# A change to a kernel

A Trainium2 kernel in raw Bass. Each change is traced through the code before it is run; then its result is given, and at the end why.

## The inputs

From the reference program:

~~~python
kernel_name = 'mk_hybrid_d1_jaxref_r8_a47c65'
~~~

The reference program's inputs, by name, type and shape:

~~~text
L0_attn_a_hidden_states: float32 [2, 512, 256]
L0_attn_a_w_qkv: float32 [768, 256]
L0_attn_a_b_qkv: float32 [768]
L0_attn_a_w_out: float32 [256, 256]
L0_attn_a_b_out: float32 [256]
L0_attn_b_q_kernel: float32 [16, 256, 128]
L0_attn_b_kv_kernel: float32 [2, 8, 256, 128]
L0_attn_b_out_kernel: float32 [16, 128, 256]
L0_attn_b_q_norm_scale: float32 [128]
L0_attn_b_k_norm_scale: float32 [128]
L0_ffn_wg_router: float32 [32, 256]
L0_ffn_w_gate: float32 [32, 256, 176]
L0_ffn_w_up: float32 [32, 256, 176]
L0_ffn_w_down: float32 [32, 176, 256]
L0_ffn_ws_gate: float32 [256, 352]
L0_ffn_ws_up: float32 [256, 352]
L0_ffn_ws_down: float32 [352, 256]
~~~

## The kernel

This version passes the check below. Parts that the changes do not touch are left out, as marked.

~~~python
from contextlib import ExitStack
import concourse.bass as bass
import numpy as np
from concourse import mybir
ALU = mybir.AluOpType
ACT = mybir.ActivationFunctionType
F32 = mybir.dt.float32
F32R = mybir.dt.float32r
BF16 = mybir.dt.bfloat16
I32 = mybir.dt.int32
U16 = mybir.dt.uint16
U32 = mybir.dt.uint32
X = mybir.AxisListType.X
P = 128
D = 256
DC = D // P
TOK = 1024
TILES = TOK // P
BATCHES = 2
BT = TILES // BATCHES
SEQ = BT * P
E = 32
TOP_K = 6
F_EXP = 176
F_SH = 352
CAP = 2 * (TOK * TOP_K // E)
SLOTS = E * CAP
ST = 2
MAIN = ST * P
assert CAP == MAIN + P
MOST_FULL = min(E, (TOK * TOP_K) // (MAIN + 1))
ROW = 296
# ... lines 33 to 35 left out
ROUNDS = (MOST_FULL + 7) // 8
F_HALF = F_EXP // 2
GU = 2 * F_EXP
F_TAIL = P // 2
F_MAIN = F_EXP - F_TAIL
assert F_HALF < F_MAIN <= P and F_TAIL < F_MAIN
RING = 3
OUTS = 4
# ... lines 44 to 51 left out
HD = 128
# ... lines 53 to 56 left out
CH = 4
# ... lines 58 to 73 left out
    def __init__(self, engine, sem, base=0):
        self.engine, self.sem, self.base, self.n = engine, sem, base, 0
# ... lines 76 to 80 left out
def program(nc, x_in, w_qkv_a, b_qkv_a, w_out_a, b_out_a, w_qkv_b, w_out_b, q_scale, k_scale, w_router,
            w_shared, w_gate_up, w_down, identity_in, before_in, rope_in, mask_in, slot_rows, expert_out, out):
    with ExitStack() as ctx:
        token_rows = nc.dram_tensor("token_rows", (SLOTS, ROW), F32, kind="Internal").ap()
# ... lines 85 to 91 left out
        x_tok = sb("x_tok", [P, TILES, D])
# ... lines 93 to 99 left out
        before = sb("before", [P, 2, P], BF16)
# ... lines 101 to 118 left out
        pool_turn = sb("pool_turn", [P, 1])
# ... lines 120 to 143 left out
        assert at <= OVER
# ... lines 145 to 150 left out
        qkT, at = part(at, 2 * DC, SEQ)
        v_a, at = part(at, BT, D)
        p_a, at = part(at, 2, SEQ)
        pT_a, at = part(at, BT, SEQ)
        ctxT, at = part(at, DC, SEQ)
        b_out_sb, at = part(at, D)
        at = 9728
        route, at = part(at, 6, TILES, E)
        gated, at = part(at, 2, SEQ)
        hid, at = part(at, 2, SEQ)
        yT, at = part(at, DC, TOK)
        rows_out = yT.rearrange("p c n -> p (c n)").rearrange("p (k m d) -> p k m d", k=OUTS, m=ST)
        odd_sums = yT.rearrange("p c n -> p (c n)").rearrange("p (i d) -> p i d", i=TILES)
        rows_in, at = part(at, 2, ST, ROW)
        third_raw, at = part(at, DC * GU + 2 * D)
        gates, at = part(at, E + 1, ST)
# ... lines 167 to 173 stand in the diff
        zeros = over[:, OVER - ZERO:OVER]
        picked = sb("picked", [P, TILES, E], BF16)
        expert_ids = sb("expert_ids", [P, E])
        fuller = sb("fuller", [P, 2, E])
        full_top = sb("full_top", [P, 8 * ROUNDS])
        full_ids = sb("full_ids", [P, 8 * ROUNDS], I32)
        full_count = sb("full_count", [P, 1], I32)
        top_ids = sb("top_ids", [P, TILES, 8], U32)
        slot_ids = sb("slot_ids", [P, TILES, TOP_K], U32)
        row_ids = sb("row_ids", [P, E + 1, ST], U32)
        unfilled = sb("unfilled", [P, E, ST + 1])
        third_id = sb("third_id", [P, 1], U32)
        slot_of = sb("slot_of", [P, ST + 1])
        bank = [ctx.enter_context(nc.psum_tensor(f"bank{k}", [P, 512], F32)) for k in range(8)]
# ... lines 188 to 199 left out
        all_added = sem("all_added")
        sums_loaded = [sem(f"sums_loaded{b}") for b in range(BATCHES)]
        def phase(prefix, names):
            return {n: sem(f"{prefix}_{n}") for n in names.split()}
# ... lines 204 to 223 left out
        def split(t, n):
            return t.rearrange("p (c n) -> p c n", c=n)
# ... lines 226 to 243 left out
        def normalising(steps, first, ready, place=BT, n=BT):
            tiles = [x_tok[:, bass.ds(first + i, 1), :].rearrange("p o d -> p (o d)") for i in range(n)]
# ... lines 246 to 254 left out
            for i in range(n):
                yield nc.vector.tensor_scalar(xn[:, place + i, 0:D], tiles[i], mean_var[:, i, 0:1],
                                              row_rstd[:, 0, i:i + 1], ALU.subtract, ALU.mult).then_inc(ready, 1)
# ... lines 258 to 285 left out
        (we_hi, we_lo), at = places(2, at, DC * GU)
# ... lines 287 to 300 left out
        def natural(weights):
            by_half = weights[:, 0:DC * GU].rearrange("p (c k n) -> p c k n", c=DC, k=2)
            return by_half[:, :, :, 0:F_MAIN], by_half[:, :, :, F_MAIN:F_EXP]
        def sorted_parts(weights):
            return [t.rearrange("p (c k n) -> p c k n", c=DC, k=2)
                    for t in (weights[:, 0:2 * DC * F_MAIN], weights[:, 2 * DC * F_MAIN:DC * GU])]
        def down_pieces(w, of):
            more = F_MAIN - F_HALF
            return ((w[0:F_HALF, 0:D], of[:, 0:D]), (w[F_HALF:F_MAIN, 0:D], of[0:more, D:2 * D]),
                    (w[0:F_TAIL, D:2 * D], of[more:F_HALF, D:2 * D]))
        def shared_loads(sp, s, first=0, end=SHT):
            for j in range(first, end):
                if j >= 2:
                    sp.wait_ge(s["whi"], j - 1)
                    sp.wait_ge(s["wlo"], j - 1)
                sp.dma_start(raw[:, j % 2, 0:SW], w_shared[j]).then_inc((s["raw0"], s["raw1"])[j % 2], 16)
        rows_of = token_rows.rearrange("(e r) d -> e r d", r=CAP)
        def expert_traffic(sp, layer, sums):
# ... lines 319 to 323 left out
            def gate_up(e):
                if e >= RING:
                    sp.wait_ge(s["ewlo"], e - RING + 1)
                elif e < 2:
                    sp.wait_ge(s["wlo"], e + 2)
                sp.dma_start(weights_in[e % RING][:, 0:DC * GU], w_gate_up[e]).then_inc(gus[e % RING], 16)
            def down(e):
                if e >= RING:
                    sp.wait_ge(s["dn_mm"], e - RING + 1)
# ... lines 333 to 335 left out
                for to, of in down_pieces(w, w_down[e]):
                    sp.dma_start(to, of).then_inc(dns[e % RING], 16)
            def rows(e):
                if e >= 2:
                    sp.wait_ge(s["t_mm"], e - 1)
                    sp.wait_ge(s["taken"], e - 1)
                sp.dma_start(rows_in[:, e % 2].rearrange("p m d -> p (m d)"), row_view[e]).then_inc(ins[e % 2], 16)
            for e in range(2):
                gate_up(e)
                down(e)
            if layer == 0:
                sp.wait_ge(cleared, CLEARED)
            gate_up(2)
            down(2)
            sp.wait_ge(sent, 16 * TILES * TOP_K * (layer + 1))
# ... lines 351 to 353 left out
            sp.dma_start(sums[0][0:TOK, :].rearrange("(i p) d -> p i d", p=P), x_tok[:, :, :]) \
                .then_inc(x_stored, 16)
            for e in range(2, 4):
                rows(e)
                gate_up(e + 1)
            for e in range(4, E + 1):
                if e < E:
                    rows(e)
                if e + 1 < E:
                    gate_up(e + 1)
# ... lines 364 to 376 stand in the diff
            sp.dma_start(x_tok[:, 0:BT, :], xv[0]).then_inc(x_loaded, 16)
            sp.dma_start(identity[:, :], identity_in).then_inc(x_loaded, 16)
            sp.dma_start(w_raw_a[:, :, :], w_qkv_a.rearrange("(c p) n -> p c n", p=P)).then_inc(wa_loaded, 16)
            sp.dma_start(b_qkv_sb[:, :], b_qkv_a).then_inc(wa_loaded, 16)
            sp.dma_start(x_tok[:, BT:TILES, :], xv[1]).then_inc(const_loaded, 16)
            sp.dma_start(w_out_a_sb[:, :, :], w_out_a.rearrange("(c p) n -> p c n", p=P)) \
                .then_inc(wo_a_loaded, 16)
            sp.dma_start(b_out_sb, b_out_a.partition_broadcast(P)).then_inc(wo_a_loaded, 16)
            sp.dma_start(before[:, :, :].bitcast(U16), before_in).then_inc(const_loaded, 16)
            sp.dma_start(mask[:, :, :], mask_in).then_inc(const_loaded, 16)
# ... lines 387 to 392 left out
            none = zeros[:, 0:TOK * D // P]
            for _, odd in (sums_0, sums_1):
                sp.dma_start(odd[0:TOK, :].rearrange("(p m) d -> p (m d)", p=P), none).then_inc(cleared, 16)
            sp.dma_start(w_out_b_sb[:, :, :], w_out_b.rearrange("n p d -> p n d")).then_inc(wb_loaded, 16)
            shared_loads(sp, f[0], end=2)
            sp.wait_ge(a["x"], 2 * BATCHES)
# ... lines 399 to 409 left out
            sp.wait_ge(f[1]["routed"], PLACES)
# ... lines 411 to 414 left out
            for b in range(BATCHES):
                sp.wait_ge(x_summed, BATCHES + b + 1)
                sp.dma_start(out[b * SEQ:(b + 1) * SEQ, :].rearrange("(i p) d -> p i d", p=P),
                             x_tok[:, BT * b:BT * (b + 1), :]).then_inc(x_stored, 16)
            sp.wait_ge(x_stored, 16 * (2 + BATCHES))
        def attention_a_pe(pe):
            pe.wait_ge(x_loaded, 32)
            with pe.Fori(0, BATCHES) as b:
                pe.wait_ge(a["xn"], BT * b + BT)
                transpose_batch(a["xnT"])
                pe.wait_ge(a["whi"], 1)
# ... lines 426 to 476 left out
        def count_earlier(pe, s, k):
            first, n = s.groups[k]
            pe.wait_ge(s["routed"], PICKS + PLACES * k)
            for i in range(first, first + n):
                to = s.counts_in[k][:, (i - first) * E:(i - first + 1) * E]
# ... lines 482 to 489 left out
        def logits_by_token(pe, s, k):
            first, n = s.groups[k]
# ... lines 492 to 497 left out
        def turn_pair(pe, s, k):
            first, n = s.groups[k]
            to = bank[k + 1]
# ... lines 501 to 505 left out
        def route_pe(pe, s, first_xn):
            pe.wait_ge(const_loaded, 64)
            pe.wait_ge(a["wlo"], 2)
            for hb in range(BATCHES):
                if hb == 0:
                    pe.wait_ge(first_xn, BT * (BATCHES + 1))
# ... lines 512 to 532 left out
        def ffn_pe(pe, layer):
# ... lines 534 to 536 left out
            def up(j, h):
                u = 2 * j + h
                tok = slice(h * SEQ, (h + 1) * SEQ)
                if h == 0:
                    pe.wait_ge(s["whi"], j + 1)
                    pe.wait_ge(s["wlo"], j + 1)
                if u == 1 and layer == 0:
                    pe.wait_ge(s["routed"], LOGITS + PLACES)
# ... lines 545 to 580 left out
            for u in range(1, 2 * SHT):
                up(u // 2, u % 2)
                if layer and u == 2:
                    pe.wait_ge(s["routed"], LOGITS + 2 * PLACES)
# ... lines 585 to 598 left out
            def turn_rows(e):
                pe.wait_ge((s["in0"], s["in1"])[e % 2], 16 * (e // 2) + 16)
                if e < 2:
                    pe.wait_ge(s["x"], TILES // 2)
                else:
                    pe.wait_ge(s["tlo"], e - 1)
                for c in range(DC):
                    for m in range(ST):
                        last = nc.tensor.transpose(bank[e % 2][:, c * MAIN + m * P:c * MAIN + (m + 1) * P],
                                                   rows_in[:, e % 2, m, c * P:(c + 1) * P], identity[:, :])
                last.then_inc(s["t_mm"], 1)
# ... lines 610 to 615 left out
            def gate_up(e):
                par = e % 2
                pe.wait_ge(s["whi"], e + SHT + 1)
                pe.wait_ge(s["ewlo"], e + 1)
                pe.wait_ge(s["thi"], e + 1)
                pe.wait_ge(s["tlo"], e + 1)
                if e >= 2:
                    pe.wait_ge(s["h"], e - 1)
                hidden_part(bank[2 + par][0:F_MAIN, 0:MAIN], par, 0, MAIN)
                hidden_part(bank[2 + par][:, MAIN:2 * MAIN], par, 2, MAIN).then_inc(s["eg_mm"], 1)
                hidden_part(bank[4 + par][0:F_MAIN, 0:MAIN], par, 1, MAIN).then_inc(s["eu_mm"], 1)
            def down_rows(e):
                par = e % 2
                w = weights_in[e % RING][:, DC * GU:]
                pe.wait_ge((s["dn0"], s["dn1"], s["dn2"])[e % RING], 48 * (e // RING) + 48)
                if e == 0:
                    pe.wait_ge(s["zeroed"], 2)
                pe.wait_ge(s["h"], e + 1)
                if e >= 2:
                    pe.wait_ge(s["copied"], ST * (e - 1))
                for m in range(ST):
                    of = slice(m * D, (m + 1) * D)
                    x = slice(m * P, (m + 1) * P)
                    nc.tensor.matmul(bank[6 + par][:, of], h_sb[0:F_MAIN, par, x], w[0:F_MAIN, 0:D], start=True, stop=False)
                    x = slice(MAIN + m * P, MAIN + (m + 1) * P)
                    last = nc.tensor.matmul(bank[6 + par][:, of], h_sb[0:F_MAIN, par, x], w[0:F_MAIN, D:2 * D],
                                            start=False, stop=True)
# ... lines 643 to 654 stand in the diff
                for c in range(DC):
# ... lines 656 to 673 stand in the diff
                w = weights_in[0][:, DC * GU:]
# ... lines 675 to 680 stand in the diff
            pe.wait_ge(bb["wlo"], 2 * DC)
            pe.wait_ge(wb_loaded, 32)
            def batch_transposes(b):
                pe.wait_ge(bb["xn"], BT * b + BT)
                if b:
                    pe.wait_ge(bb["v"], K_CHUNKS * BT * b)
                transpose_batch(bb["xnT"])
            s = f[1]
            def turn_first():
                pe.wait_ge(bb["xn"], BT * (BATCHES + 1))
# ... lines 691 to 709 left out
            def project(t, c):
                n = CHUNKS * t + c
                if t == TILES - 1:
                    if c < DC:
                        pe.wait_ge(s["turned"], c + 1)
                    elif c == 2:
                        pe.wait_ge(s["routed"], LOGITS)
# ... lines 717 to 733 left out
            def transposed(t, m):
# ... lines 735 to 744 left out
                last.then_inc(bb["t_mm"], 1)
# ... lines 746 to 796 left out
            for t in range(TILES):
                more = t + 1 < TILES
# ... lines 799 to 843 left out
        def attention_a_act(act):
            act.wait_ge(wa_loaded, 32)
            nc.scalar.activation(wa_hi, w_raw_a, ACT.Copy).then_inc(a["whi"], 1)
            act.wait_ge(const_loaded, 64)
            nc.scalar.activation(wr_hi[:, :, :], w_raw_router, ACT.Copy).then_inc(a["whi"], 1)
            with act.Fori(0, BATCHES) as b:
                for c in range(DC):
                    act.wait_ge(a["xnT"], DC * b + c + 1)
                    nc.scalar.activation(xT_hi[:, c, 0:SEQ], bank[c][:, :], ACT.Copy).then_inc(a["xhi"], 1)
# ... lines 853 to 856 left out
                def exponentials(q):
# ... lines 858 to 860 left out
                    nc.scalar.activation(p_a[:, q % 2, :], bank[SCORE_BANKS[q]][:, :], ACT.Exp, bias=nb[:, q, 0:1],
                                         scale=1.0 / 16.0, accum_out=lsum[:, q, 0:1]).then_inc(a["exp"], 1)
                def copy_probs(q):
                    act.wait_ge(a["pt_mm"], BT * b + q + 1)
                    nc.scalar.activation(pT_a[:, :, q * P:(q + 1) * P], split(bank[2 + q % 2][:, :], BT),
                                         ACT.Copy).then_inc(a["pt"], 1)
# ... lines 867 to 875 left out
        def shared_weights_act(act, s, j):
# ... lines 877 to 879 left out
            nc.scalar.activation(wf_hi[:, j % 2, :], raw[:, j % 2, 0:SW], ACT.Copy).then_inc(s["whi"], 1)
        def route_exponentials(act, s, k):
            act.wait_ge(s["routed"], LOGITS + PLACES * k)
            nc.scalar.activation(s.routes[k][:, 1], s.routes[k][:, 0], ACT.Exp).then_inc(routed_exp, 1)
        def round_pair(act, s, k):
            first, n = s.groups[k]
# ... lines 886 to 888 left out
        def ffn_act(act, layer):
            s = f[layer]
            def split_tokens(hb):
# ... lines 892 to 896 left out
                nc.scalar.activation(hid[:, hb, :], bank[6 + hb][:, :], ACT.Copy).then_inc(s["logitT"], 1)
# ... lines 898 to 906 left out
            for u in range(2 * SHT):
# ... lines 908 to 911 left out
                nc.scalar.activation(gated[:, h, :], bank[4 + 3 * h][:, :], ACT.Silu).then_inc(s["silu"], 1)
# ... lines 913 to 917 left out
                nc.scalar.activation(h_hi[:, h, :], hid[:, h, :], ACT.Copy).then_inc(s["hhi"], 1)
# ... lines 919 to 922 left out
            for h in range(2):
                act.wait_ge(s["d_mm"], s.earlier["d_mm"] + 2 * (SHT - 1) + h + 1)
                nc.scalar.activation(yT[:, 0, h * SEQ:(h + 1) * SEQ], bank[2 * h][:, :], ACT.Copy) \
                    .then_inc(s["y0"], 1)
            def split_gate_up(e):
                act.wait_ge((s["gu0"], s["gu1"], s["gu2"])[e % RING], 16 * (e // RING) + 16)
                if e >= 2:
                    act.wait_ge(s["eu_mm"], e - 1)
                for to, of in zip(sorted_parts(we_hi[:, e % 2]), natural(weights_in[e % RING])):
                    last = nc.scalar.activation(to, of, ACT.Copy)
                last.then_inc(s["whi"], 1)
            def split_rows(e):
                act.wait_ge(s["t_mm"], e + 1)
                if e >= 2:
                    act.wait_ge(s["eu_mm"], e - 1)
                nc.scalar.activation(xe_hi[:, e % 2, :], bank[e % 2][:, :], ACT.Copy).then_inc(s["thi"], 1)
            def silu(e):
                act.wait_ge(s["eg_mm"], e + 1)
                if e == 0:
                    act.wait_ge(x_stored, 16 * (layer + 1))
                if e >= 2:
                    act.wait_ge(s["h"], e - 1)
                nc.scalar.activation(gate_sb[:, e % 2, :], bank[2 + e % 2][:, :], ACT.Silu).then_inc(s["gate"], 1)
            def copy_result(e):
                par = e % 2
                act.wait_ge(s["dn_mm"], e + 1)
                act.wait_ge(s["taken"], e + 1)
                if e >= OUTS:
                    act.wait_ge((s["out0"], s["out1"])[par], 16 * ST * ((e - OUTS) // 2 + 1))
                for m in range(ST):
                    nc.scalar.activation(rows_out[:, e % OUTS, m, :], bank[6 + par][:, m * D:(m + 1) * D], ACT.Copy,
                                         scale=gates[:, e, m:m + 1]).then_inc(s["copied"], 1)
            split_gate_up(0)
            split_gate_up(1)
            split_rows(0)
            split_rows(1)
            for e in range(E):
                if e >= 2:
                    copy_result(e - 2)
                silu(e)
# ... lines 963 to 970 stand in the diff
                for to, of in zip(sorted_parts(we_hi[:, 0]), natural(landed)):
                    last = nc.scalar.activation(to, of, ACT.Copy)
                last.then_inc(s["whi"], 1)
            def more_rows(j):
                act.wait_ge(s["t_mm"], j + (E + 1))
                both = split(xe_hi[:, 0, :], DC)
                nc.scalar.activation(both[:, :, 0:P], split(bank[0][:, :], DC)[:, :, 0:P], ACT.Copy) \
                    .then_inc(s["thi"], 1)
            def more_down(j):
# ... lines 980 to 1008 stand in the diff
        def attention_b_act(act):
            act.wait_ge(wb_loaded, 32)
            w_raw = split(w_raw_b, DC)
            for c in range(DC):
                nc.scalar.activation(halves[:, 0, c * WB:(c + 1) * WB], w_raw[:, c, 0:WB], ACT.Copy) \
                    .then_inc(bb["whi"], 1)
                nc.scalar.activation(wb(0, c, CHUNKS - 1), w_raw[:, c, WB:QKV_B], ACT.Copy).then_inc(bb["whi"], 1)
            KQ = K_CHUNKS + Q_CHUNKS
            def round_rows(b):
                for c in range(DC):
                    act.wait_ge(bb["xnT"], DC * b + c + 1)
                    nc.scalar.activation(xT_hi[:, c, 0:SEQ], bank[c][:, :], ACT.Copy).then_inc(bb["xhi"], 1)
            def square(t, c):
                act.wait_ge(bb["proj"], CHUNKS * t + c + 1)
                src = bank[c % 2][:, :]
                if c < KQ:
# ... lines 1025 to 1027 left out
                    for h in range(CH):
                        of = slice(h * HD, (h + 1) * HD)
# ... lines 1030 to 1032 left out
                else:
                    k = (c - KQ) * CH * HD
                    nc.scalar.activation(v_b[:, t % 3, k:k + CH * HD], src, ACT.Copy).then_inc(bb["v"], 1)
            def copy_transposed(t, m):
                c = T_ORDER[m]
                act.wait_ge(bb["t_mm"], KQ * t + m + 1)
# ... lines 1039 to 1042 left out
                nc.scalar.activation(dst, split(bank[2][:, :], CH), ACT.Copy).then_inc(bb["t"], 1)
            def exponentials(t, g):
# ... lines 1045 to 1049 left out
                for h in range(2):
                    last = nc.scalar.activation(p_b[:, n % 2, h, keys], s_b[:, n % 2, h, keys], ACT.Exp,
                                                bias=nb[:, n % 4, h:h + 1],
                                                scale=rqs[:, t % 2, 2 * g + h:2 * g + h + 1],
                                                accum_out=lsum[:, n % 4, h:h + 1])
                last.then_inc(bb["exp"], 1)
            def copy_probs(t, g):
# ... lines 1057 to 1061 left out
                nc.scalar.activation(pT_b[:, n % 2, k, :], split(bank[3][:, :], 2)[:, k, :],
                                     ACT.Copy).then_inc(bb["pt"], 1)
            def copy_encoded(t, g):
# ... lines 1065 to 1067 left out
                nc.scalar.activation(encT[:, 2 * g:2 * g + 2, :], split(bank[7][:, 0:D], 2),
                                     ACT.Copy).then_inc(bb["e"], 1)
# ... lines 1070 to 1076 left out
            for t in range(TILES):
                more = t + 1 < TILES
                for g in range(NKV):
                    if g == 0 and more and (t + 1) % BT == 0:
                        round_rows((t + 1) // BT)
                    if g == 0 and t == TILES - 2:
                        for c in range(DC):
                            act.wait_ge(s["xnT"], c + 1)
                            nc.scalar.activation(early_xT[:, c, :], bank[c][:, :], ACT.Copy).then_inc(s["turned"], 1)
# ... lines 1086 to 1122 left out
        def attention_a_dve(dve):
            dve.wait_ge(x_loaded, 32)
            normalise(Steps(dve, a["step"]), 0, a["xn"])
            dve.wait_ge(a["whi"], 1)
            nc.vector.tensor_tensor(wa_lo, w_raw_a, wa_hi.bitcast(F32), ALU.subtract).then_inc(a["wlo"], 1)
            dve.wait_ge(const_loaded, 64)
            dve.wait_ge(a["whi"], 2)
            nc.vector.tensor_tensor(wr_lo[:, :, :], w_raw_router, wr_hi[:, :, :].bitcast(F32), ALU.subtract) \
                .then_inc(a["wlo"], 1)
            with dve.Fori(0, BATCHES) as b:
# ... lines 1133 to 1160 left out
                for k in range(2):
                    dve.wait_ge(a["o_mm"], 2 * b + k + 1)
                    xt = x_tok[:, bass.ds(BT * b + 2 * k, 2), :]
                    nc.vector.tensor_tensor(xt, xt, split(bank[6 + k][:, :], 2), ALU.add).then_inc(a["x"], 1)
                assert steps.n == STEPS_A, steps.n
        def add_sums(dve, layer, b):
            dve.wait_ge(sums_loaded[b], 32 * (layer + 1))
            xt = x_tok[:, BT * b:BT * (b + 1), :]
            nc.vector.tensor_tensor(xt, xt, odd_sums[:, BT * b:BT * (b + 1), :], ALU.add).then_inc(x_summed, 1)
        def shared_weights_dve(s, j):
            nc.vector.wait_ge(s["whi"], j + 1)
            nc.vector.tensor_tensor(wf_lo[:, j % 2, :], raw[:, j % 2, 0:SW],
                                    wf_hi[:, j % 2, :].bitcast(F32), ALU.subtract).then_inc(s["wlo"], 1)
        def rest_of_pair(dve, s, k):
            first, n = s.groups[k]
# ... lines 1176 to 1179 left out
        def choosing(dve, s, steps, k):
            first, n = s.groups[k]
            tiles = range(first, first + n)
# ... lines 1183 to 1212 left out
            yield nc.vector.tensor_tensor(picked[:, of, :], r[:, 3], r[:, 4], ALU.add).then_inc(s["routed"], 1)
# ... lines 1214 to 1223 left out
            yield nc.vector.tensor_tensor(xn[:, place:place + n, D:ID], r[:, 2], spread(small[:, 2, of], E),
                                          ALU.mult).then_inc(s["routed"], 1)
        def placing(dve, s, steps, k):
            first, n = s.groups[k]
# ... lines 1228 to 1234 left out
            yield nc.vector.tensor_tensor(r[:, 5], before_me, r[:, 4], ALU.add).then_inc(s["counted"], 1)
# ... lines 1236 to 1245 left out
            yield nc.vector.scalar_tensor_tensor(slot_ids[:, of, :], slots, -1.0, nowhere, ALU.add, ALU.add) \
                .then_inc(s["routed"], 1)
# ... lines 1248 to 1250 left out
        def ffn_dve(dve, layer, between=None):
# ... lines 1252 to 1276 left out
            if layer == 0:
                split_tokens(0)
                dve.wait_ge(a["x"], 2 * BATCHES)
# ... lines 1280 to 1330 left out
            nc.vector.memset(turn[:, :], 0.0).then_inc(s["routed"], 1)
# ... lines 1332 to 1340 left out
            for k in range(TILES // 2):
                dve.wait_ge(s["yt_mm"], s.earlier["yt_mm"] + k + 1)
                xt = x_tok[:, 2 * k:2 * k + 2, :]
                nc.vector.tensor_tensor(xt, xt, split(bank[4 + k][:, :], 2), ALU.add).then_inc(s["x"], 1)
            def split_rows(e):
                if e >= 2:
                    dve.wait_ge(s["eu_mm"], e - 1)
# ... lines 1348 to 1350 left out
            def take(e):
# ... lines 1352 to 1354 left out
                nc.vector.tensor_tensor(row_ids[:, e, :], rows_in[:, par, :, ID], unfilled[:, e, 0:ST],
                                        ALU.max).then_inc(s["taken"], 1)
            def hidden(e):
                par = e % 2
                dve.wait_ge(s["gate"], e + 1)
                dve.wait_ge(s["eu_mm"], e + 1)
                if e >= 2:
                    dve.wait_ge(s["dn_mm"], e - 1)
                if e == 0:
                    dve.wait_ge(s["zeroed"], 2)
                nc.vector.tensor_tensor(h_sb[0:F_MAIN, par, 0:MAIN], gate_sb[0:F_MAIN, par, 0:MAIN],
                                        bank[4 + par][0:F_MAIN, 0:MAIN], ALU.mult)
                nc.vector.tensor_tensor(h_sb[0:F_TAIL, par, MAIN:2 * MAIN], gate_sb[0:F_TAIL, par, MAIN:2 * MAIN],
                                        bank[2 + par][F_TAIL:P, MAIN:2 * MAIN], ALU.mult).then_inc(s["h"], 1)
            def split_gate_up(e):
                dve.wait_ge(s["whi"], e + SHT + 1)
                if e >= 2:
                    dve.wait_ge(s["eu_mm"], e - 1)
                for to, of, hi in zip(sorted_parts(we_lo[:, e % 2]), natural(weights_in[e % RING]),
                                      sorted_parts(we_hi[:, e % 2])):
                    last = nc.vector.tensor_tensor(to, of, hi.bitcast(F32), ALU.subtract)
                last.then_inc(s["ewlo"], 1)
            split_gate_up(0)
            split_gate_up(1)
            for e in range(2):
                split_rows(e)
                take(e)
            for e in range(E):
                hidden(e)
                if e + 2 < E:
# ... lines 1385 to 1391 stand in the diff
                    last = nc.vector.tensor_tensor(to, of, hi.bitcast(F32), ALU.subtract)
                last.then_inc(s["ewlo"], 1)
            def more_rows(j):
                dve.wait_ge(s["thi"], j + (E + 1))
# ... lines 1396 to 1424 stand in the diff
                add_sums(dve, layer, b)
        def split_weights_b(c):
            w_raw = split(w_raw_b, DC)
            nc.vector.wait_ge(bb["whi"], 2 * c + 2)
            part_hi = halves[:, 0, c * WB:(c + 1) * WB]
            nc.vector.tensor_tensor(halves[:, 1, c * WB:(c + 1) * WB], w_raw[:, c, 0:WB],
                                    part_hi.bitcast(F32), ALU.subtract).then_inc(bb["wlo"], 1)
            nc.vector.tensor_tensor(wb(1, c, CHUNKS - 1), w_raw[:, c, WB:QKV_B],
                                    wb(0, c, CHUNKS - 1).bitcast(F32), ALU.subtract).then_inc(bb["wlo"], 1)
# ... lines 1434 to 1436 left out
        def attention_b_dve(dve):
            s = f[1]
            KQ = K_CHUNKS + Q_CHUNKS
            dve.wait_ge(x_summed, BATCHES)
# ... lines 1441 to 1443 left out
            def rest_of_rows(b):
                for c in range(DC):
                    dve.wait_ge(bb["xhi"], DC * b + c + 1)
                    nc.vector.tensor_tensor(xT_lo[:, c, 0:SEQ], bank[c][:, :], xT_hi[:, c, 0:SEQ].bitcast(F32),
                                            ALU.subtract).then_inc(bb["xlo"], 1)
            def residual(t):
                dve.wait_ge(bb["o_mm"], NKV * (t + 1))
                xt = x_tok[:, t, :]
                nc.vector.tensor_tensor(xt, xt, bank[4][:, 0:D], ALU.add).then_inc(bb["x"], 1)
            def rotate(t, c, newton):
# ... lines 1454 to 1462 left out
                for half in range(2):
                    to = slice(half * HD // 2, (half + 1) * HD // 2)
# ... lines 1465 to 1470 left out
            def maximum(t, g, newton):
                n = NKV * t + g
                first = 0 if t % BT else P
# ... lines 1474 to 1536 left out
            for t in range(TILES):
                more = t + 1 < TILES
# ... lines 1539 to 1546 left out
                if t == TILES - 1:
                    dve.wait_ge(bb["x"], TILES - 2)
                    dve.wait_ge(bb["t_mm"], KQ * TILES)
# ... lines 1550 to 1615 left out
        def ffn_pool(pool, layer, sums, between=None):
            s = f[layer]
            for g, (first, n) in enumerate(s.groups):
                if first + n == TILES:
                    if layer:
                        pool.wait_ge(bb["x"], TILES)
                    else:
                        pool.wait_ge(s["routed"], 1)
                    nc.gpsimd.memset(third_raw[:, DC * GU + D:], 0.0).then_inc(s["zeroed"], 1)
                pool.wait_ge(s["routed"], PLACES * (g + 1))
                for i in range(first, first + n):
                    for k in range(TOP_K):
                        nc.gpsimd.indirect_dma_start(
                            out=token_rows, out_offset=bass.IndirectOffsetOnAxis(ap=slot_ids[:, i, k:k + 1], axis=0),
                            in_=xn[:, xn_tile(i), :], in_offset=None, bounds_check=SLOTS - 1, oob_is_err=False) \
                            .then_inc(sent, 16)
            if between:
                between(pool)
            def add_rows(e):
                k, par = e // 2, e % 2
                outs = (s["out0"], s["out1"])[par]
                if k:
                    pool.wait_ge(outs, 16 * ST * k)
                for m in range(ST):
                    pool.wait_ge(s["copied"], ST * e + m + 1)
                    nc.gpsimd.indirect_dma_start(
                        out=sums[par], out_offset=bass.IndirectOffsetOnAxis(ap=row_ids[:, e, m:m + 1], axis=0),
                        in_=rows_out[:, e % OUTS, m, :], in_offset=None, bounds_check=TOK - 1, oob_is_err=False,
# ... lines 1644 to 1696 stand in the diff
        def _(pool):
            nc.gpsimd.iota(expert_ids[:, :], pattern=[[1, E]], base=0, channel_multiplier=0,
                           allow_small_or_imprecise_dtypes=True).then_inc(made, 1)
            nc.gpsimd.memset(zeros, 0.0).then_inc(made, 1)
            nc.gpsimd.memset(raw[:, :, SW:], 0.0).then_inc(made, 1)
            for t, pattern, base, by in (
                    (slot_of[:, 0:ST], [[1, ST]], 0, ST), (slot_of[:, ST:ST + 1], [[1, 1]], MAIN, 1),
                    (xn[:, BT:TILES, ID], [[P, BT]], 0, 1), (xn[:, 0:BT, ID], [[P, BT]], SEQ, 1)):
                nc.gpsimd.iota(t, pattern=pattern, base=base, channel_multiplier=by,
                               allow_small_or_imprecise_dtypes=True)
            nc.gpsimd.memset(xn[:, :, ID + 1:ROW], 0.0).then_inc(made, 1)
            pool.wait_ge(wo_a_loaded, 32)
            with pool.Fori(0, BATCHES) as b:
                pool.wait_ge(a["xn"], BT * b + BT)
                xt = x_tok[:, bass.ds(BT * b, BT), :]
                nc.gpsimd.tensor_tensor(xt, xt, b_out_sb.unsqueeze(1).to_broadcast([P, BT, D]), ALU.add) \
# ... lines 1713 to 1716 left out
            for t in range(TILES):
                for c in range(KQ):
                    n = KQ * t + c
                    pool.wait_ge(bb["rotated"], n + 1)
                    if c >= 4:
                        pool.wait_ge(bb["t_mm"], KQ * t + T_ORDER.index(c - 2) + 1)
                    elif t:
                        last = c if c < K_CHUNKS else c + 2
                        pool.wait_ge(bb["t_mm"], KQ * (t - 1) + T_ORDER.index(last) + 1)
                    nc.gpsimd.tensor_tensor(roped[PLACE[c]], by_twos(rope_a[:, c % 2]), by_twos(rope_b[:, c % 2]),
                                            ALU.add).then_inc(bb["rot"], 1)
                    if c == K_CHUNKS:
                        pool.wait_ge(bb["rk"], t + 1)
                        pool.wait_ge(bb["rot"], n)
                        for k in range(K_CHUNKS):
                            scale = rk[:, t % 2, k * CH:(k + 1) * CH].rearrange("p (i h) -> p i h", i=2)
                            nc.gpsimd.tensor_tensor(roped[k], roped[k],
                                                    scale.unsqueeze(3).to_broadcast([P, 2, CH // 2, HD]),
                                                    ALU.mult).then_inc(bb["krot"], 1)
# ... lines 1736 to 1739 left out
    before = np.stack([np.triu(np.full((P, P), one), 1), np.full((P, P), one)], 1)
# ... lines 1741 to 1748 left out
def kernel(L0_attn_a_hidden_states, L0_attn_a_w_qkv, L0_attn_a_b_qkv, L0_attn_a_w_out, L0_attn_a_b_out,
# ... lines 1750 to 1766 left out
    w_gate_up = np.concatenate([arr(L0_ffn_w_gate), arr(L0_ffn_w_up)], 2)
    w_gate_up = w_gate_up.reshape(E, DC, P, GU).transpose(0, 2, 1, 3).reshape(E, P, DC * GU)
    w_down = arr(L0_ffn_w_down).reshape(E, 2, F_HALF, D).transpose(0, 2, 1, 3).reshape(E, F_HALF, 2 * D)
    identity, before, rope, mask = constants()
# ... lines 1771 to 1799 left out
~~~

## The check

Each version is built for the chip and then run in the instruction-level simulator with its race detector on. The run must end, and the outputs must be finite and agree with the reference within bounds. A version can fail by a data race, a semaphore race, a deadlock, NaN or inf, wrong values, a read of memory that it has not written, or a refusal by the build. The simulator fills memory that was never written with NaN and refuses most reads of bytes that still belong to an earlier tile.

## Change 1, to the kernel above

~~~diff
--- before.py
+++ after.py
@@ -167,7 +167,10 @@
         assert at <= OVER
         gate_h = x_tok[:, :, :].rearrange("p i d -> p (i d)").rearrange("p (k r n) -> p k r n", k=2, r=2)
         gate_sb, h_sb = gate_h[:, 0], gate_h[:, 1]
+        third_out = gated[:, 0, 0:D]
         weights_in = [raw[:, 1], raw[:, 0], third_raw]
+        landed = third_raw
+        assert (E - 3) % RING == 2 and (E - 2) % RING == 0 and (E - 2) % 2 == 0
         early_xT = raw[:, 0, 0:DC * SEQ].rearrange("p (c n) -> p c n", c=DC)
         early_route = raw[:, 1, 0:6 * BT * E].rearrange("p (r i e) -> p r i e", r=6, i=BT)
         middle_route = raw[:, 0, SW:SW + 6 * 2 * E].rearrange("p (r i e) -> p r i e", r=6, i=2)
@@ -364,13 +367,41 @@
                 if e > 4:
                     down(e - 2)
             down(E - 1)
+            def third(j):
+                e = sp.value_load(full_ids[0:1, bass.ds(j, 1)], min_val=0, max_val=E - 1)
+                sp.dma_start(landed[:, 0:DC * GU], w_gate_up[bass.ds(e, 1)].rearrange("o p n -> p (o n)")) \
+                    .then_inc(s["more"], 16)
+                sp.dma_start(rows_in[:, 0, 0, :], rows_of[bass.ds(e, 1), MAIN:CAP, :].rearrange("o p d -> p (o d)")) \
+                    .then_inc(s["more"], 16)
+                w = landed[:, DC * GU:]
+                for to, of in down_pieces(w, w_down[bass.ds(e, 1)].rearrange("o p n -> p (o n)")):
+                    sp.dma_start(to, of).then_inc(s["more"], 16)
+            sp.wait_ge(s["routed"], s.full)
+            sp.wait_ge(s["ewlo"], E - 2)
+            sp.wait_ge(s["dn_mm"], E - 2)
+            sp.wait_ge(s["t_mm"], E - 1)
+            sp.wait_ge(s["taken"], E - 1)
+            third(0)
+            count = sp.value_load(full_count[0:1, 0:1], min_val=1, max_val=MOST_FULL)
+            with sp.Fori(0, count) as j:
+                sp.wait_ge(s["ewlo"], j + (E + 1))
+                sp.wait_ge(s["dcopy"], j + 1)
+                sp.wait_ge(s["t_mm"], j + (E + 1))
+                sp.wait_ge(s["taken"], j + (E + 1))
+                third(j + 1)
         def sums_back(sp, layer, sums):
+            s = f[layer]
+            def load(b, t, of):
+                sp.dma_start(t[:, BT * b:BT * (b + 1), :],
+                             of[b * SEQ:(b + 1) * SEQ, :].rearrange("(i p) d -> p i d", p=P)) \
+                    .then_inc(sums_loaded[b], 16)
+            sp.wait_ge(s["out0"], 16 * ST * (E // 2))
+            sp.wait_ge(s["out1"], 16 * ST * (E // 2))
+            for b in range(BATCHES):
+                load(b, odd_sums, sums[1])
             sp.wait_ge(all_added, layer + 1)
             for b in range(BATCHES):
-                tiles = slice(BT * b, BT * (b + 1))
-                for t, of in ((x_tok, sums[0]), (odd_sums, sums[1])):
-                    sp.dma_start(t[:, tiles, :], of[b * SEQ:(b + 1) * SEQ, :].rearrange("(i p) d -> p i d", p=P)) \
-                        .then_inc(sums_loaded[b], 16)
+                load(b, x_tok, sums[0])
         @block.sync
         def _(sp):
             xv = x_in.rearrange("(b i p) d -> b p i d", b=BATCHES, p=P)
@@ -643,12 +674,6 @@
                 last.then_inc(s["dn_mm"], 1)
             turn_rows(0)
             turn_rows(1)
-            for e in range(E):
-                gate_up(e)
-                if e + 2 < E:
-                    turn_rows(e + 2)
-                if e:
-                    down_rows(e - 1)
             def turn_more(j):
                 pe.wait_ge(s["more"], 80 * j + 80)
                 pe.wait_ge(s["tlo"], j + E)
@@ -656,18 +681,14 @@
                     last = nc.tensor.transpose(bank[0][:, c * MAIN:c * MAIN + P],
                                                rows_in[:, 0, 0, c * P:(c + 1) * P], identity[:, :])
                 last.then_inc(s["t_mm"], 1)
-            turn_more(0)
-            down_rows(E - 1)
-            count = pe.value_load(full_count[0:1, 0:1], min_val=1, max_val=MOST_FULL)
-            with pe.Fori(0, count) as j:
+            def gate_up_more(j):
                 pe.wait_ge(s["whi"], j + (E + SHT + 1))
                 pe.wait_ge(s["ewlo"], j + (E + 1))
                 pe.wait_ge(s["tlo"], j + (E + 1))
-                pe.wait_ge(s["h"], j + E)
                 hidden_part(bank[2][0:F_MAIN, 0:P], 0, 0, P)
                 hidden_part(bank[2][:, MAIN:MAIN + P], 0, 2, P).then_inc(s["eg_mm"], 1)
                 hidden_part(bank[4][0:F_MAIN, 0:P], 0, 1, P).then_inc(s["eu_mm"], 1)
-                turn_more(j + 1)
+            def down_more(j):
                 pe.wait_ge(s["dcopy"], j + 1)
                 pe.wait_ge(s["h"], j + (E + 1))
                 pe.wait_ge(s["copied"], j + ST * E)
@@ -675,6 +696,20 @@
                 nc.tensor.matmul(bank[6][:, 0:D], h_sb[0:F_MAIN, 0, 0:P], w[0:F_MAIN, 0:D], start=True, stop=False)
                 nc.tensor.matmul(bank[6][:, 0:D], h_sb[0:F_MAIN, 0, MAIN:MAIN + P], w[0:F_MAIN, D:2 * D],
                                  start=False, stop=True).then_inc(s["dn_mm"], 1)
+            for e in range(E):
+                gate_up(e)
+                if e + 2 < E:
+                    turn_rows(e + 2)
+                if e:
+                    down_rows(e - 1)
+            turn_more(0)
+            down_rows(E - 1)
+            gate_up_more(0)
+            count = pe.value_load(full_count[0:1, 0:1], min_val=1, max_val=MOST_FULL)
+            with pe.Fori(0, count) as j:
+                down_more(j)
+                turn_more(j + 1)
+                gate_up_more(j + 1)
         def attention_b_pe(pe):
             KQ = K_CHUNKS + Q_CHUNKS
             pe.wait_ge(bb["whi"], 2 * DC)
@@ -963,8 +998,6 @@
                 if e + 2 < E:
                     split_gate_up(e + 2)
                     split_rows(e + 2)
-            landed = weights_in[(E - 3) % RING]
-            assert (E - 3) % RING == 2 and (E - 2) % RING == 0
             def more_gate_up(j):
                 act.wait_ge(s["more"], 80 * j + 80)
                 act.wait_ge(s["eu_mm"], j + (E - 1))
@@ -980,29 +1013,28 @@
                 act.wait_ge(s["dn_mm"], j + (E - 1))
                 nc.scalar.activation(weights_in[0][0:F_MAIN, DC * GU:], landed[0:F_MAIN, DC * GU:], ACT.Copy) \
                     .then_inc(s["dcopy"], 1)
+            def silu_more(j):
+                act.wait_ge(s["eg_mm"], j + (E + 1))
+                act.wait_ge(s["h"], j + (E - 1))
+                nc.scalar.activation(split(gate_sb[:, 0, :], 2)[:, :, 0:P], split(bank[2][:, :], 2)[:, :, 0:P],
+                                     ACT.Silu).then_inc(s["gate"], 1)
             copy_result(E - 2)
             more_gate_up(0)
             more_rows(0)
             more_down(0)
             copy_result(E - 1)
+            silu_more(0)
             count = act.value_load(full_count[0:1, 0:1], min_val=1, max_val=MOST_FULL)
             with act.Fori(0, count) as j:
-                act.wait_ge(s["eg_mm"], j + (E + 1))
-                nc.scalar.activation(split(gate_sb[:, 0, :], 2)[:, :, 0:P], split(bank[2][:, :], 2)[:, :, 0:P],
-                                     ACT.Silu).then_inc(s["gate"], 1)
-                act.wait_ge(s["more"], 80 * j + 160)
-                act.wait_ge(s["eu_mm"], j + (E + 1))
-                for to, of in zip(sorted_parts(we_hi[:, 0]), natural(landed)):
-                    last = nc.scalar.activation(to, of, ACT.Copy)
-                last.then_inc(s["whi"], 1)
-                more_rows(j + 1)
                 act.wait_ge(s["dn_mm"], j + (E + 1))
                 act.wait_ge(s["taken"], j + (E + 1))
-                act.wait_ge(s["out0"], 16 * j + 16 * ST * (E // 2))
-                nc.scalar.activation(rows_out[:, 0, 0, :], bank[6][:, 0:D], ACT.Copy, scale=gates[:, E, 0:1]) \
+                act.wait_ge(s["out0"], 16 * j + 16 * ST * (E // 2 - 1))
+                nc.scalar.activation(third_out, bank[6][:, 0:D], ACT.Copy, scale=gates[:, E, 0:1]) \
                     .then_inc(s["copied"], 1)
-                nc.scalar.activation(weights_in[0][0:F_MAIN, DC * GU:], landed[0:F_MAIN, DC * GU:], ACT.Copy) \
-                    .then_inc(s["dcopy"], 1)
+                more_gate_up(j + 1)
+                more_rows(j + 1)
+                more_down(j + 1)
+                silu_more(j + 1)
             act.wait_ge(s["ewlo"], count + (E + 1))
             act.wait_ge(s["tlo"], count + (E + 1))
             nc.scalar.activation(pause[:, :], expert_ids[:, 0:1], ACT.Copy)
@@ -1385,7 +1417,6 @@
                     split_gate_up(e + 2)
                     split_rows(e + 2)
                     take(e + 2)
-            landed = weights_in[(E - 3) % RING]
             def more_gate_up(j):
                 dve.wait_ge(s["whi"], j + (E + SHT + 1))
                 for to, of, hi in zip(sorted_parts(we_lo[:, 0]), natural(landed), sorted_parts(we_hi[:, 0])):
@@ -1396,29 +1427,34 @@
                 nc.vector.tensor_tensor(split(xe_lo[:, 0, :], DC)[:, :, 0:P], split(bank[0][:, :], DC)[:, :, 0:P],
                                         split(xe_hi[:, 0, :].bitcast(F32), DC)[:, :, 0:P],
                                         ALU.subtract).then_inc(s["tlo"], 1)
-            def take_more(j, first=False):
-                dve.wait_ge(s["more"], 80 * j + 80)
-                if not first:
-                    dve.wait_ge(s["ids"], 3 * j)
+            def take_more(j):
                 e = dve.value_load(full_ids[0:1, bass.ds(j, 1)], min_val=0, max_val=E - 1)
                 nc.vector.tensor_copy(gates[:, E, 0:1], rows_in[:, 0, 0, bass.ds(D + e, 1)])
                 nc.vector.tensor_tensor(third_id[:, :], rows_in[:, 0, 0, ID:ID + 1],
                                         unfilled[:, bass.ds(e, 1), ST], ALU.max).then_inc(s["taken"], 1)
-            dve.wait_ge(s["ewlo"], E)
-            more_gate_up(0)
-            more_rows(0)
-            take_more(0, first=True)
-            count = dve.value_load(full_count[0:1, 0:1], min_val=1, max_val=MOST_FULL)
-            with dve.Fori(0, count) as j:
+            def hidden_more(j):
                 dve.wait_ge(s["gate"], j + (E + 1))
                 dve.wait_ge(s["eu_mm"], j + (E + 1))
+                dve.wait_ge(s["dn_mm"], j + (E - 1))
                 nc.vector.tensor_tensor(h_sb[0:F_MAIN, 0, 0:P], gate_sb[0:F_MAIN, 0, 0:P], bank[4][0:F_MAIN, 0:P],
                                         ALU.mult)
                 nc.vector.tensor_tensor(h_sb[0:F_TAIL, 0, MAIN:MAIN + P], gate_sb[0:F_TAIL, 0, MAIN:MAIN + P],
                                         bank[2][F_TAIL:P, MAIN:MAIN + P], ALU.mult).then_inc(s["h"], 1)
+            more_gate_up(0)
+            more_rows(0)
+            dve.wait_ge(s["more"], 80)
+            take_more(0)
+            hidden_more(0)
+            count = dve.value_load(full_count[0:1, 0:1], min_val=1, max_val=MOST_FULL)
+            with dve.Fori(0, count) as j:
                 more_gate_up(j + 1)
                 more_rows(j + 1)
+                dve.wait_ge(s["more"], 80 * j + 160)
+                dve.wait_ge(s["copied"], j + (ST * E + 1))
+                dve.wait_ge(s["ids"], 2 * j + 1)
                 take_more(j + 1)
+                dve.wait_ge(s["dn_mm"], j + (E + 1))
+                hidden_more(j + 1)
             for c in range(DC if between else 0):
                 between(c)
             for b in range(BATCHES):
@@ -1644,53 +1680,26 @@
                         compute_op=ALU.add).then_inc(outs, 16)
             pool.wait_ge(x_stored, 16 * (layer + 1))
             nc.gpsimd.memset(h_sb[:, :, MAIN:2 * MAIN], 0.0).then_inc(s["zeroed"], 1)
-            def load_more(j, first=False):
-                e = pool.value_load(full_ids[0:1, bass.ds(j, 1)], min_val=0, max_val=E - 1)
-                if first:
-                    pool.wait_ge(s["ewlo"], E - 2)
-                    pool.wait_ge(s["dn_mm"], E - 2)
-                    pool.wait_ge(s["t_mm"], E - 1)
-                    pool.wait_ge(s["taken"], E - 1)
-                else:
-                    pool.wait_ge(s["ewlo"], j + E)
-                    pool.wait_ge(s["dcopy"], j)
-                    pool.wait_ge(s["t_mm"], j + E)
-                    pool.wait_ge(s["taken"], j + E)
-                    pool.wait_ge(s["ids"], 3 * j - 2)
-                nc.gpsimd.tensor_tensor(pool_turn[:, :], expert_ids[:, 0:1], expert_ids[:, 0:1], ALU.add) \
-                    .then_inc(s["ids"], 1)
-                landed = weights_in[(E - 3) % RING]
-                pool.dma_start(landed[:, 0:DC * GU],
-                               w_gate_up[bass.ds(e, 1)].rearrange("o p n -> p (o n)")).then_inc(s["more"], 16)
-                w = landed[:, DC * GU:]
-                for to, of in down_pieces(w, w_down[bass.ds(e, 1)].rearrange("o p n -> p (o n)")):
-                    pool.dma_start(to, of).then_inc(s["more"], 16)
-                pool.dma_start(rows_in[:, 0, 0, :], rows_of[bass.ds(e, 1), MAIN:CAP, :]
-                               .rearrange("o p d -> p (o d)")).then_inc(s["more"], 16)
             pool.wait_ge(s["routed"], s.full)
-            for e in range(E - 2):
-                add_rows(e)
-            load_more(0, first=True)
-            for e in range(E - 2, E):
+            for e in range(E):
                 add_rows(e)
             count = pool.value_load(full_count[0:1, 0:1], min_val=1, max_val=MOST_FULL)
             with pool.Fori(0, count) as j:
-                load_more(j + 1)
+                pool.wait_ge(s["taken"], j + (E + 1))
+                nc.gpsimd.tensor_tensor(row_ids[:, E, 0:1], third_id[:, :], expert_ids[:, 0:1].bitcast(U32), ALU.add) \
+                    .then_inc(s["ids"], 1)
+                pool.wait_ge(s["ids"], 2 * j + 1)
                 pool.wait_ge(s["copied"], j + (ST * E + 1))
                 pool.wait_ge(s["out0"], 16 * j + 16 * ST * (E // 2))
-                nc.gpsimd.tensor_tensor(row_ids[:, E, 0:1], third_id[:, :], expert_ids[:, 0:1].bitcast(U32), ALU.add) \
-                    .then_inc(s["ids"], 1)
-                pool.wait_ge(s["ids"], 3 * j + 3)
                 nc.gpsimd.tensor_tensor(pool_turn[:, :], expert_ids[:, 0:1], expert_ids[:, 0:1], ALU.add) \
                     .then_inc(s["ids"], 1)
                 nc.gpsimd.indirect_dma_start(
                     out=sums[0], out_offset=bass.IndirectOffsetOnAxis(ap=row_ids[:, E, 0:1], axis=0),
-                    in_=rows_out[:, 0, 0, :], in_offset=None, bounds_check=TOK - 1, oob_is_err=False,
+                    in_=third_out, in_offset=None, bounds_check=TOK - 1, oob_is_err=False,
                     compute_op=ALU.add).then_inc(s["out0"], 16)
-            pool.wait_ge(s["more"], 80 * count + 80)
             pool.wait_ge(s["out0"], 16 * count + 16 * ST * (E // 2))
             pool.wait_ge(s["out1"], 16 * ST * (E // 2))
-            pool.wait_ge(s["ids"], 3 * count + 1)
+            pool.wait_ge(s["ids"], 2 * count)
             nc.gpsimd.tensor_tensor(pool_turn[:, :], expert_ids[:, 0:1], expert_ids[:, 0:1],
                                     ALU.add).then_inc(all_added, 1)
         @block.gpsimd
~~~

### Trace

1. Hunks in order.
 - Setup: `third_out = gated[:, 0, 0:D]` is new, and `landed = third_raw` is now global.
 - SP: `third(j)` issues five DMAs (s["more"], 80 a round), with a loop over `count`. `sums_back` loads `odd_sums` before `all_added` and `x_tok` after it.
 - PE: the loop is rotated. `gate_up_more(0)` runs before it; `down_more(j)`, `turn_more(j + 1)` and `gate_up_more(j + 1)` run inside it (banks 0, 2, 4, 6).
 - ACT: `silu_more(0)` runs before the loop and `silu_more(j + 1)` inside. The result goes to `third_out`, with a new out0 constant.
 - DVE: `hidden_more(0)` runs before the loop and `hidden_more(j + 1)` inside. The ids counts are now 2 a round.
 - Pool: `load_more` is removed, the scatter reads `third_out`, and the final wait on s["more"] is gone.

2. Can SP's first `third(0)` overwrite live data? `landed` is ring slot 2, which holds expert 29. The wait `ewlo >= 30` covers its split, with `whi` before it through DVE's own wait. `dn_mm >= 30` covers `down_rows(29)`. `rows_in[:, 0]` holds expert 30, and `t_mm >= 31` and `taken >= 31` cover it. `routed >= s.full` stands before the `full_ids` load. Closed.

3. Later loads. In the loop at j=0, SP waits for ewlo 33, dcopy 1, t_mm 33 and taken 33, which are exactly the counts after `more_gate_up(0)`, `more_down(0)`, `turn_more(0)` and `take_more(0)`. The last trip loads index `count`. MOST_FULL is min(32, 6144 // 257) = 23 and ROUNDS is 3, so index 23 lies inside 24 columns. Each round adds 5*16 = 80, and the next round is issued only after all consumers, which had waited for 80j+80. No ambiguous count arises on s["more"].

4. Does the rotation deadlock?
 - `gate_up_more(0)` needs ewlo 33 and tlo 33, both from DVE before its loop. Then come `silu_more(0)` on eg_mm 33 and h 31, and `hidden_more(0)` on gate 33, eu_mm 33 and dn_mm 31.
 - `down_more(0)` needs dcopy 1, h 33 and copied 64, all reachable.
 - ACT at j=0 needs dn_mm 33 from `down_more(0)` and taken 33.
 - DVE at j=0 runs `more_gate_up(1)` on whi from ACT, which follows the copy. It then needs copied 65 and ids 1. Pool gives ids 1 after taken 33.
 No cycle.

5. PSUM banks. `gate_up_more(1)` writes banks 2 and 4 after ewlo 34, and DVE reaches ewlo 34 only after `hidden_more(0)`, which read both; gate 33 came before that. `turn_more(1)` writes bank 0 after `tlo >= 33`, which follows both readers. `down_more(1)` writes bank 6 after copied 65. Ordered.

6. `odd_sums` aliases `yT` and `rows_out`. SP's early load waits for out0 >= 512 and out1 >= 512. ST*16 = 32 adds per parity give 32*16 = 512, so every `rows_out` read has finished, and the third scatter no longer uses `rows_out`. Pool's waits order the third adds after 512. The early load closes.

7. `third_out` reuse. ACT waits `16 * j + 16 * ST * (E // 2 - 1)`: 480 at j=0, 496 at j=1, 512 at j=2. Scatter 0 raises out0 from 512 to 528. Does anything else hold copy 1 behind scatter 0's read? ACT also needs dn_mm 34 and taken 34. `take_more(1)` needs `ids >= 1`, which Pool increments before it issues scatter 0. `down_more(1)` needs copied 65, from copy 0 itself. Nothing in that chain waits for scatter 0 to complete. With count at least 2, ACT's write of `third_out` is unordered with the DMA's read. The value 496 can also be met by either m of expert 30, as both DMAs may be in flight. For count 1 this place is quiet, and the actual count is not printed.

8. Who writes `x_tok` near the end? `gate_h = x_tok[...]` with k=2, r=2 gives `gate_sb` columns 0 to 1023 and `h_sb` columns 1024 to 2047. SP's `load(b, x_tok, sums[0])` writes both after `all_added >= layer + 1`. Before the change the loop ran silu and the product only for j < count, and the trailing round stopped at splits outside `x_tok`. Now the last trip (j = count-1) runs `silu_more(count)`, which writes `gate_sb`, and `hidden_more(count)`, which writes `h_sb`.

9. Is `all_added` held behind those two? Take count = 1. Pool waits for taken 33, ids 1, copied 65, out0 512, then out0 528, out1 512 and ids 2. Copied 65 is ACT's copy at j=0, and `more_gate_up(1)`, `more_rows(1)`, `more_down(1)` and `silu_more(1)` follow it on ACT. Taken 33 is `take_more(0)`. ids is Pool's own. None of these needs gate 34 or h 34. SP itself waits only for ewlo 33, dcopy 1, t_mm 33 and taken 33 before `third(1)`, then out0, out1 and all_added. Its loads therefore carry no order after gate 34 or h 34.

10. Opposite order: could the silu be forced before the load through another path? ACT's closing waits on `ewlo` and `tlo` hold only ACT. DVE runs `hidden_more(count)` before `add_sums`, but `add_sums` waits for the load and does not delay it. The Trainium skill's overview says engines run in parallel and synchronise only through semaphores, so unsynchronised access to the same memory is a hazard. ACT's write of `gate_sb` columns 0 to 127 and 256-column-half counterparts, and DVE's write of `h_sb`, thus share bytes with SP's DMA and nothing orders them. The removed Pool wait `more >= 80*count + 80` would not have covered them either.

11. Correction to the columns in step 10: `split(gate_sb[:, 0, :], 2)` has halves of 256, so the silu writes columns 0 to 127 and 256 to 383. All lie inside tiles 0 and 1 of `x_tok`.

12. Weighing: the `x_tok` overlap exists for every count from the minimum of 1, in layer 0 already. The `third_out` overlap needs count of 2 or more and may be met earlier, with a semaphore ambiguity beside it. Lost residual sums would be the consequence of some timings, but the detector should report unordered accesses first. A data race is forecast.

Verdict before the run: it fails with a data race (chance of passing: 4 in 100).

### Result

The version failed with a data race.

~~~text
RaceCondition: Single-core race (core 0)
WRITE(x_tok) without proper synchronization with prior op WRITE(x_tok) that updates sums_loaded0 to 32, but this WRITE only waited on sums_loaded0 >= 0. The prior op is SDMA packets on HWDGE queue of SP (qSPDynamicHW) engines 0,1,2,3,4,5,6,7,8,9,10,11,12,13,14,15 (#209 on engine 0).
Prior Instruction I-487 :  SP DMACopy wait:S[all_added]>=1 out=[dt.float32@x_tok_set:[[2048, 128], [256, 4], [1, 256]]] in=[dt.float32@slot_rows_set:[[256, 128], [32768, 4], [1, 256]]] queue=qSPDynamicHW mode=Copy oob_is_err=True cce_op=AluOpType.bypass single_packet=False ant_dge_precooked=True  update:S[sums_loaded0]+=16
Current Instruction I-6574 : ACT Activation wait:S[f0_h]>=R[Activation_tmp_6561] out=[dt.float32@x_tok_set:[[2048, 128], [256, 2], [1, 128]]] in=[dt.float32@bank2_set:[[512, 128], [256, 2], [1, 128]], 0, 1, 0] func=ActivationFunctionType.Silu  update:S[f0_gate]++1
~~~

## Trying a fix

Steps 8 to 11 found it: I-6574 is `silu_more` on `f0_h`, writing `gate_sb` inside `x_tok`, unordered with I-487, SP's load behind `all_added`, which updates `sums_loaded0`. SP must await h of `count + (E + 1)`. ACT's exit, step 7's `third_out` reuse and `row_ids` reuse need waits too.

~~~diff
--- before.py
+++ after.py
@@ -390,4 +390,5 @@
                 sp.wait_ge(s["taken"], j + (E + 1))
                 third(j + 1)
+            sp.wait_ge(s["h"], count + (E + 1))
         def sums_back(sp, layer, sums):
             s = f[layer]
@@ -1029,5 +1030,5 @@
                 act.wait_ge(s["dn_mm"], j + (E + 1))
                 act.wait_ge(s["taken"], j + (E + 1))
-                act.wait_ge(s["out0"], 16 * j + 16 * ST * (E // 2 - 1))
+                act.wait_ge(s["out0"], 16 * j + 16 * ST * (E // 2))
                 nc.scalar.activation(third_out, bank[6][:, 0:D], ACT.Copy, scale=gates[:, E, 0:1]) \
                     .then_inc(s["copied"], 1)
@@ -1036,4 +1037,5 @@
                 more_down(j + 1)
                 silu_more(j + 1)
+            act.wait_ge(s["eu_mm"], count + (E + 1))
             act.wait_ge(s["ewlo"], count + (E + 1))
             act.wait_ge(s["tlo"], count + (E + 1))
@@ -1687,9 +1689,9 @@
             with pool.Fori(0, count) as j:
                 pool.wait_ge(s["taken"], j + (E + 1))
+                pool.wait_ge(s["out0"], 16 * j + 16 * ST * (E // 2))
                 nc.gpsimd.tensor_tensor(row_ids[:, E, 0:1], third_id[:, :], expert_ids[:, 0:1].bitcast(U32), ALU.add) \
                     .then_inc(s["ids"], 1)
                 pool.wait_ge(s["ids"], 2 * j + 1)
                 pool.wait_ge(s["copied"], j + (ST * E + 1))
-                pool.wait_ge(s["out0"], 16 * j + 16 * ST * (E // 2))
                 nc.gpsimd.tensor_tensor(pool_turn[:, :], expert_ids[:, 0:1], expert_ids[:, 0:1], ALU.add) \
                     .then_inc(s["ids"], 1)
~~~

The last `hidden_more(count)` raises h to count + 33 after its wait on gate, so SP's `x_tok` load follows both writes. Copy j and the rewrite of `row_ids` now follow scatter j - 1 at 512 + 16j; scatter j - 1 waits for nothing later, so no cycle arises. The `eu_mm` wait covers PE's last reads of the split weights. The main risk is left-out code of the next phase that reuses `gated` while the last scatter reads `third_out`. Chance of passing: 72 in 100.

The patched version gave wrong values.

~~~text
output 0 (2, 512, 256): relative error 1.253e-01 (under 2e-2 is asked for); farthest at (0, 6, 205): 5.293441295623779 for 9.369752883911133
~~~

### A second try, on top of the first

The first try's race is gone, and the run now ends with wrong values that it hid: relative error 1.253e-01 where 2e-2 is allowed. Recounting the third rounds' semaphores, ids and gates finds no misplaced count, so an ordered overwrite is left. The one new destination is `third_out = gated[:, 0, 0:D]`, in the shared overlay from column 11264. It is likely, from left-out lines, that something of attention B is put over that part once `gated` is dead; ACT's later copy then spoils it without a race. The result needs a place with printed users only. `gate_sb[:, 1]` lies in `x_tok`, expert 31 is its last user, and rounds use only `gate_sb[:, 0]`. Returning to `rows_out` would collide with the early `odd_sums` load.

~~~diff
--- before.py
+++ after.py
@@ -168,5 +168,5 @@
         gate_h = x_tok[:, :, :].rearrange("p i d -> p (i d)").rearrange("p (k r n) -> p k r n", k=2, r=2)
         gate_sb, h_sb = gate_h[:, 0], gate_h[:, 1]
-        third_out = gated[:, 0, 0:D]
+        third_out = gate_sb[:, 1, 0:D]
         weights_in = [raw[:, 1], raw[:, 0], third_raw]
         landed = third_raw
~~~

ACT's copy 0 waits for dn_mm 33, which follows h 33 and so DVE's last read of `gate_sb[:, 1]` at h 32. Later copies wait for the previous scatter, and the `x_tok` load waits for `all_added`, behind the last scatter. No space is added and no wait changes. The risk is the diagnosis: the overlap with something of attention B rests on left-out lines, and another value fault would remain. Chance of passing: 77 in 100.

The patched version passed the check.

The run bears out the new place of `third_out`: only that line changed, and the values agree. Both faults shown are cured. That something of attention B lay there remains a guess at left-out lines, and so does the need for ACT's `eu_mm` wait. The `out0` waits were not tested alone. SP's h wait also delays the `odd_sums` load; just before the `x_tok` load it would keep that overlap. The patched version was not run on a chip.

## Why change 1 failed

The Trainium skill's architecture page gives the rule for the race: engines synchronise only through semaphores, and unsynchronised access to the same memory is a real hazard. In the original kernel, silu and product ran only for j < `count`. Each fed a down matmul, a copy and a scatter that `all_added` covered. A chip could be harmed: a late Silu replaces loaded sums in tiles 0 and 1 (not run).

The second fault is one of placement. Ordering makes reuse of memory free of races, but does not make the bytes dead: a buffer needs a region that holds no live value from its first write to its last read. Before the change the third rounds copied into `rows_out[:, 0, 0, :]`, a place that the expert phase already used for results, and `odd_sums` was loaded over it only after `all_added`. The change moved the result to `gated`. Moving it off again, with no wait changed, restored the values. What lived there stands in left-out lines.

The trace in hindsight. Steps 8 and 9 decided the race: the round with index `count`, and the missing path from gate 34 or h 34 to `all_added`. The message names the `gate_sb` half alone; the `h_sb` half has the same missing order by the code.

The missing order on `third_out` that step 7 found is also real by the code. At j = 1 ACT waits for out0 496, while scatter 0 ends at 528. The patched version waits for 528 there. No run shown reports it, and the actual `count` rests on lines left out.

The trace asked who reuses `third_out`, but not whether `gated` was free to take it. Only the first try's run, with the race gone, showed wrong values. Nor did it ask about `row_ids[:, E, 0:1]`, which Pool rewrote before its wait for the previous scatter; the first try moved that wait ahead.

To carry over. When a software-pipelined loop is rotated so that stages run for j + 1, list every buffer the discarded last round writes, aliases included. Check that each later use of such a buffer is ordered after that round too. When a result moves into an overlay, check that nothing live shares its bytes: a race detector does not report an overwrite that is in order.
